# A change to a kernel

A Trainium2 kernel in raw Bass. Each change is traced through the code before it is run; then its result is given, and at the end why.

## The inputs

From the reference program:

~~~python
kernel_name = 'mk_audio_tower_d1_tok_audfeat256_r4_5776eb'
~~~

The reference program's inputs, by name, type and shape:

~~~text
x: float32 [8, 750, 64]
L0_tok_w_real: float32 [64, 64, 16]
L0_tok_w_imag: float32 [64, 64, 16]
L0_tok_phases: float32 [16]
L0_attn_W_ih_0: float32 [256, 64]
L0_attn_W_hh_0: float32 [256, 256]
L0_attn_b_ih_0: float32 [256]
L0_attn_b_hh_0: float32 [256]
L0_attn_W_ih_1: float32 [256, 256]
L0_attn_W_hh_1: float32 [256, 256]
L0_attn_b_ih_1: float32 [256]
L0_attn_b_hh_1: float32 [256]
L0_attn_fc_w: float32 [64, 256]
L0_attn_fc_b: float32 [64]
L0_ffn_w1s: float32 [255, 64]
L0_ffn_b1s: float32 [255]
L0_ffn_w2s: float32 [255, 64, 64]
L0_ffn_b2s: float32 [255, 64]
~~~

## The kernel

This version passes the check below. Parts that the changes do not touch are left out, as marked.

~~~python
import concourse.bass as bass
from concourse import mybir
from contextlib import ExitStack
F32 = mybir.dt.float32
F16 = mybir.dt.float16
BF16 = mybir.dt.bfloat16
I32 = mybir.dt.int32
ALU = mybir.AluOpType
ACT = mybir.ActivationFunctionType
AX = mybir.AxisListType
P = 128
B, SIN, CH, K = 8, 750, 64, 16
S = SIN - K + 1
NT = B * S
H = 256
KH, MH = H // P, H // P
C = 15
NCH = S // C
TT = C * B
XCOLS = (SIN - 1) * B
XQ = 4
GT = 7
GROUPS = NCH // GT
LEVELS = 8
NODES = 2 ** LEVELS - 1
INNER = NODES // 2
LEAVES = 2 ** (LEVELS - 1)
WROWS = CH + 1
WCOLS = LEVELS * CH
WIN = 64
NPAIR = -(-((NT + LEAVES * (WIN - 1)) // WIN) // 2)
NWIN = 2 * NPAIR
NSLOT = NWIN * WIN
RES, XP, PW, IDX = 0, CH, 2 * CH, 2 * CH + LEVELS
ROW = IDX + 1
NOBODY = 16384
WSCALE = 256.0
EPS = 1e-5
PI = 3.141592653589793
TWO_PI_HIGH = 6.28125
TWO_PI_LOW = 2 * PI - TWO_PI_HIGH
ROUND = 1.5 * 2 ** 23
NORM_LINKS = 4
MASK_LINKS = 13
N_POOL_SETUP = 26
WQ = 8
N_TABLE_DMAS = sum(1 + min(2 ** l, LEAVES >> l) for l in range(LEVELS))
assert NCH * C == S and GROUPS * GT == NCH and XCOLS % XQ == 0
def stages(c):
    return dict(rec0=c < NCH, rec1=0 <= c - 2 < NCH, fc=0 <= c - 3 < NCH, in1=0 <= c - 1 < NCH,
                in0=c + 1 < NCH, norm=0 <= c - 4 < NCH, path=0 <= c - 5 < NCH)
FIRST_FULL = 7
UNROLL = 4
ROUNDS = (NCH - 1 - FIRST_FULL) // UNROLL
def run_chunks(eng, chunk):
    for c in range(FIRST_FULL):
        chunk(c, c % 2, stages(c))
    with eng.Fori(0, ROUNDS) as j:
        for i in range(FIRST_FULL, FIRST_FULL + UNROLL):
            chunk(UNROLL * j + i, i % 2, stages(FIRST_FULL))
    for c in range(FIRST_FULL + UNROLL * ROUNDS, NCH + 5):
        chunk(c, c % 2, stages(c))
NB = 8
AHEAD = 5
HEAD = NB + NPAIR % NB
LOOPS = (NPAIR - HEAD) // NB - 1
def run_pairs(eng, pair):
    for w in range(HEAD):
        pair(w, w % NB, w // NB)
    with eng.Fori(0, LOOPS) as j:
        for i in range(HEAD, HEAD + NB):
            pair(NB * j + i, i % NB, j + i // NB)
    for w in range(HEAD + LOOPS * NB, NPAIR):
        pair(w, w % NB, w // NB)
def is_known(number, value):
    return isinstance(number, int) and number == value
def tile_of(t, tensor):
    return tensor[:, bass.ds(t, 1), :].rearrange("p a c -> p (a c)")
def tower(nc, xT, w_real, w_imag, phases, wih0, whh0, bih0, bhh0, wih1, whh1, bih1, bhh1,
          fcw, fcb, w1, b1, w2, b2, out):
    w_leaf = nc.dram_tensor("w_leaf", (LEAVES * WROWS, 2 * WCOLS), F16, kind="Internal").ap()
    sorted_in = nc.dram_tensor("sorted_in", (NSLOT, ROW), F32, kind="Internal").ap()
    with ExitStack() as ctx:
        def sb(name, shape, dt=F32):
            return ctx.enter_context(nc.sbuf_tensor(name, shape, dt))
        def sem(name):
            return ctx.enter_context(nc.semaphore(name))
# ... lines 88 to 111 left out
        ones_2 = sb("ones_2", [2, P], F16)
        w1_f = sb("w1_f", [P, NODES])
        b1_f = sb("b1_f", [1, NODES])
        b1_p = sb("b1_p", [1, 2, NODES], F16)
        w1_hi = sb("w1_hi", [P, NODES], F16)
        w1_lo = sb("w1_lo", [CH + 2, NODES], F16)
        w2_f = sb("w2_f", [P, 2, LEAVES // WQ * CH])
        w2_p = sb("w2_p", [P, LEAVES, 2, CH], F16)
# ... lines 120 to 122 left out
        before = sb("before", [TT, P], BF16)
# ... lines 124 to 127 left out
        mhalf = sb("mhalf", [TT, 1])
        descale = sb("descale", [TT, LEVELS])
        empty = sb("empty", [P, ROW])
        first_p = sb("first_p", [P, 1])
# ... lines 132 to 153 left out
        xbT = sb("xbT", [CH + 2, P], F16)
        sc = [sb(f"sc{q}", [TT, NODES]) for q in range(2)]
        mask = [sb(f"mask{q}", [TT, NODES]) for q in range(2)]
        right = sb("right", [TT, INNER])
        picked = sb("picked", [TT, NODES])
        plog = sb("plog", [TT, LEVELS])
        pws = sb("pws", [TT, LEVELS])
        over_xp = x_p[0:TT, :, :].rearrange("p a n -> p (a n)")
        mask_bf = over_xp[:, 0:NCH * LEAVES].bitcast(BF16).rearrange("p (t f) -> p t f", f=LEAVES)
        rk = sb("rk", [P, 2, LEAVES])
        rkm = sb("rkm", [TT, LEAVES])
# ... lines 165 to 180 left out
        def over_x2(rows, words):
            used[0] += words
            return x2[0:rows, used[0] - words:used[0]]
# ... lines 184 to 187 left out
        xsT = [w2_f[0:WROWS, 0, i * P:(i + 1) * P].bitcast(F16).rearrange("r (a n) -> r a n", a=2)
               for i in range(NB)]
        wl = [[w2_p[0:WROWS, (2 * i + h) * LEVELS:(2 * i + h + 1) * LEVELS, :, :] for h in range(2)]
              for i in range(NB)]
        assert used[0] <= XCOLS
        ix = sb("ix", [P, NB], I32)
        banks = [ctx.enter_context(nc.psum_tensor(f"bank{i}", [P, 512], F32)) for i in range(8)]
# ... lines 195 to 211 left out
        s_lo = [sem(f"h{l}_low_ready") for l in range(2)]
        s_fc, s_h2, s_bn, s_stat, s_xp, s_xrow, s_xpT, s_xpTc, s_sc, s_scc = [sem(n) for n in (
            "fc_done h2_ready bn_ready stats_ready xp_ready xrow_ready xp_transposed xpT_copied scores_done "
            "scores_copied").split()]
        s_mask, s_m7, s_lev, s_plog, s_pw, s_pws, s_rk, s_rkc, s_rkm, s_cnt, s_rankt, s_rank = [sem(n) for n in (
            "masks_ready leaf_mask_ready level_scores plog_ready pw_ready pw_scaled rank_done rank_copied "
            "rkm_ready cnt_ready rank_t_ready rank_ready").split()]
# ... lines 219 to 242 left out
        def _(sp):
# ... lines 244 to 262 left out
            sp.dma_start(b1_f[0:1, :], b1).then_inc(s_w1load, 16)
            sp.dma_start(b2_f[0:INNER, 0, :], b2[0:INNER, :]).then_inc(s_b2load, 16)
            sp.dma_start(b2_f[:, 1, :], b2[INNER:, :]).then_inc(s_b2load, 16)
            def path_matrices(g):
                n = LEAVES // WQ
                if g >= 2:
                    sp.wait_ge(s_w2p, g - 1)
                up = min(n, INNER - g * n)
                dst = w2_f[:, g % 2, :].rearrange("p (n o) -> p n o", o=CH)
                sp.dma_start(dst[0:CH, 0:up, :],
                             w2[g * n:g * n + up, :, :].rearrange("n d o -> d n o")).then_inc(s_w2load[g % 2], 16)
                sp.dma_start(dst[CH:P, :, :],
                             w2[INNER + g * n:INNER + (g + 1) * n, :, :].rearrange("n d o -> d n o")).then_inc(s_w2load[g % 2], 16)
            path_matrices(0)
            path_matrices(1)
# ... lines 278 to 290 left out
            table = w_leaf.rearrange("(f r) c -> r f c", r=WROWS)
            for l in range(LEVELS):
                last = l == LEVELS - 1
                n0, n, rep = (0 if last else 2 ** l - 1), 2 ** l, LEAVES >> l
                cols = slice(l * 2 * CH, (l + 1) * 2 * CH)
# ... lines 296 to 308 left out
            sp.wait_ge(s_leaves, 1)
            loaded = [None]
            def matrices(w, b, uses):
                if is_known(w, 0):
                    leaves = sp.value_load(pair_leaves[0:1, 0:1])
                elif b % 2:
                    loaded[0] = sp.value_load(four_leaves[0:1, bass.ds(NB // 2 * uses + (b - 1) // 2, 1)])
                    leaves = loaded[0] % LEAVES ** 2
                else:
                    leaves = loaded[0] // LEAVES ** 2
                if not is_known(uses, 0):
                    sp.wait_ge(s_y, w - NB + 1)
                for h, leaf in enumerate((leaves % LEAVES, leaves // LEAVES)):
                    sp.dma_start(wl[b][h].rearrange("r l a o -> r (l a o)"),
                                 w_leaf[bass.ds(leaf * WROWS, WROWS), :]).then_inc(s_wl[b], 16)
            def load(w, b, uses):
                if not is_known(uses, 0):
                    matrices(w, b, uses)
            for b in range(NB):
# ... lines 328 to 330 left out
        def _(pool):
            done = [0]
            def setup(ins):
                done[0] += 1
                ins.then_inc(s_pool, 1)
                pool.wait_ge(s_pool, done[0])
# ... lines 337 to 352 left out
            setup(pool.memset(first_p[:, :], 0.0))
            setup(pool.affine_select(out=first_p[:, :], in_=first_p[:, :], compare_op=ALU.not_equal, fill=1.0,
                                     base=0, pattern=[[-1, 1]], channel_multiplier=1))
            setup(pool.memset(eps_t[:, :], EPS))
            setup(pool.memset(mhalf[:, :], -0.5))
            setup(pool.memset(descale[:, :], 1 / WSCALE))
            setup(pool.memset(empty[:, :], 0.0))
            setup(pool.memset(empty[:, IDX:IDX + 1].bitcast(I32), NOBODY))
            setup(pool.memset(cnt[:, :], 0.0))
            for q in range(2):
                setup(pool.memset(mask[q][:, 0:1], 1.0))
            setup(pool.iota(win_no[:, :], pattern=[[1, NWIN]], base=0, channel_multiplier=0,
                            allow_small_or_imprecise_dtypes=True))
            setup(pool.iota(xrow[:, :, IDX:IDX + 1].bitcast(I32), pattern=[[TT, NCH], [1, 1]], base=0,
                            channel_multiplier=1))
            assert done[0] == N_POOL_SETUP, done[0]
            step = [0]
            def link(ins):
                step[0] += 1
                ins.then_inc(s_w2s, 1)
                pool.wait_ge(s_w2s, step[0])
            pool.wait_ge(s_b2load, 32)
            for half, rows in ((0, slice(0, INNER)), (1, slice(0, P))):
                link(pool.tensor_scalar(b2_f[rows, half, :], b2_f[rows, half, :], WSCALE, None, ALU.mult))
                link(pool.tensor_copy(b2_p[rows, half, 0, :], b2_f[rows, half, :]))
                last = pool.tensor_tensor(b2_p[rows, half, 1, :], b2_f[rows, half, :], b2_p[rows, half, 0, :],
                                          ALU.subtract)
                if half == 0:
                    link(last)
            last.then_inc(s_b2p, 1)
            pool.wait_ge(s_b2p, 1)
            n = LEAVES // WQ
            for g in range(WQ):
                pool.wait_ge(s_w2load[g % 2], 32 * (g // 2 + 1))
                parts = [(P, n)] if g < WQ - 1 else [(P, n - 1), (None, 1)]
                for m, (rows_n, k) in enumerate(parts):
                    rows = slice(0, P) if rows_n else slice(CH, P)
                    k0 = 0 if rows_n else n - 1
                    src = w2_f[rows, g % 2, k0 * CH:(k0 + k) * CH].rearrange("p (n o) -> p n o", o=CH)
                    dst = w2_p[rows, g * n + k0:g * n + k0 + k, :, :]
                    link(pool.tensor_scalar(src, src, WSCALE, None, ALU.mult))
                    link(pool.tensor_copy(dst[:, :, 0, :], src))
                    last = pool.tensor_tensor(dst[:, :, 1, :], src, dst[:, :, 0, :], ALU.subtract)
                    if m < len(parts) - 1:
                        link(last)
                last.then_inc(s_w2p, 1)
                pool.wait_ge(s_w2p, g + 1)
            def norm(t, q):
                step = [0]
                def link(ins):
                    step[0] += 1
                    ins.then_inc(s_norm_link, 1)
                    pool.wait_ge(s_norm_link, t * NORM_LINKS + step[0])
                pool.wait_ge(s_stat, t + 1)
                link(pool.tensor_tensor(rs2[:, :], mv[:, 1:2], eps_t[:, :], ALU.add))
                link(pool.tensor_tensor(rs2[:, :], rs2[:, :], mhalf[:, :], ALU.pow))
                link(pool.tensor_tensor(d2[:, :], tile_of(t, xrow)[:, RES:XP], mv[:, 0:1].broadcast_to([TT, CH]),
                                        ALU.subtract))
                link(pool.tensor_tensor(xn[:, :], d2[:, :], rs2[:, :].broadcast_to([TT, CH]), ALU.mult))
                pool.sem_inc(s_passed, 1)
                pool.tensor_copy(xp[:, 0, :], xn[:, :]).then_inc(s_xp, 1)
                pool.wait_ge(s_xp, 2 * t + 1)
                pool.tensor_tensor(xp[:, 1, :], xn[:, :], xp[:, 0, :], ALU.subtract).then_inc(s_xp, 1)
                pool.wait_ge(s_xp, 2 * t + 2)
                pool.sem_inc(s_passed, 1)
                pool.tensor_copy(tile_of(t, xrow)[:, XP:PW].bitcast(F16),
                                 xp[:, :, :].rearrange("p a c -> p (a c)")).then_inc(s_xrow, 1)
                assert step[0] == NORM_LINKS
            def masks(t, q):
                step = [0]
                def link(ins):
                    step[0] += 1
                    ins.then_inc(s_mask_link, 1)
                    pool.wait_ge(s_mask_link, t * MASK_LINKS + step[0])
                pool.wait_ge(s_scc, t + 1)
                pool.sem_inc(s_passed, 1)
                link(pool.tensor_scalar(right[:, :], sc[q][:, 0:INNER], 0.0, None, ALU.is_gt))
                for l in range(LEVELS - 1):
                    a, n = 2 ** l - 1, 2 ** l
                    kids = mask[q][:, 2 * n - 1:4 * n - 1].rearrange("p (n t) -> p n t", t=2)
                    yes = pool.tensor_tensor(kids[:, :, 1], mask[q][:, a:a + n], right[:, a:a + n], ALU.mult)
                    link(yes)
                    no = pool.tensor_tensor(kids[:, :, 0], mask[q][:, a:a + n], kids[:, :, 1], ALU.subtract)
                    if l < LEVELS - 3:
                        link(no)
                    else:
                        no.then_inc(s_mask, 1)
                        if l == LEVELS - 3:
                            pool.wait_ge(s_mask, 2 * t + 1)
                pool.wait_ge(s_mask, 2 * t + 2)
                pool.tensor_copy(tile_of(t, mask_bf), mask[q][:, INNER:NODES]).then_inc(s_m7, 1)
                assert step[0] == MASK_LINKS, step[0]
            def ranks(t, q):
                pool.wait_ge(s_rkc, t + 1)
                if not (isinstance(t, int) and t == 0):
                    pool.wait_ge(s_rank, t)
                pool.tensor_tensor(rkm[:, :], rk[0:TT, 0, :], cnt[0:TT, :], ALU.add).then_inc(s_rkm, 1)
                pool.wait_ge(s_rkm, t + 1)
                pool.tensor_tensor(cnt[:, :], cnt[:, :], rk[:, 1, :], ALU.add).then_inc(s_cnt, 1)
                pool.wait_ge(s_cnt, t + 1)
            def chunk(c, q, on):
                if on["norm"]:
                    norm(c - 4, q)
                if on["path"]:
                    ranks(c - 5, 1 - q)
                if on["norm"]:
                    masks(c - 4, q)
            pool.wait_ge(s_x1, GROUPS)
            run_chunks(pool, chunk)
            for i in range(NB):
                pool.memset(xsT[i][CH:WROWS, 0, :], 1.0).then_inc(s_pool, 1)
            pool.wait_ge(s_pool, N_POOL_SETUP + NB)
            pool.wait_ge(s_fill, 16)
            pool.wait_ge(s_pws, NCH)
            pool.wait_ge(s_xrow, NCH)
            for t in range(NCH):
                if t % 7 == 0:
                    pool.wait_ge(s_pos, t // 7 + 1)
                pool.indirect_dma_start(sorted_in, bass.IndirectOffsetOnAxis(ap=pos[:, t:t + 1], axis=0),
                                        xrow[:, t, :], None).then_inc(s_scat, 16)
            def store(w, b, uses):
                pool.wait_ge(s_ixc, w + 1)
                pool.wait_ge(s_o, w + 1)
                pool.sem_inc(s_passed, 1)
                pool.indirect_dma_start(out, bass.IndirectOffsetOnAxis(ap=ix[:, b:b + 1], axis=0), os_[b], None,
                                        bounds_check=NT - 1, oob_is_err=False).then_inc(s_out[b], 16)
            run_pairs(pool, store)
            for b in range(NB):
                pool.wait_ge(s_out[b], 16 * len(range(b, NPAIR, NB)))
        @block.vector
        def _(dve):
            v = nc.vector
            chain = [0]
            def link(ins):
                chain[0] += 1
                ins.then_inc(s_dchain, 1)
                dve.wait_ge(s_dchain, chain[0])
            dve.wait_ge(s_wc, 64)
            link(v.tensor_scalar(trig[:, 0, :], ph[:, :], PI / 2, None, ALU.add))
            link(v.tensor_copy(trig[:, 1, :], ph[:, :]))
            link(v.tensor_scalar(turns[:, :, :], trig[:, :, :], 1 / (2 * PI), ROUND, ALU.mult, ALU.add))
            link(v.tensor_scalar(turns[:, :, :], turns[:, :, :], ROUND, None, ALU.subtract))
            link(v.scalar_tensor_tensor(trig[:, :, :], turns[:, :, :], -TWO_PI_HIGH, trig[:, :, :],
                                        ALU.mult, ALU.add))
            link(v.scalar_tensor_tensor(trig[:, :, :], turns[:, :, :], -TWO_PI_LOW, trig[:, :, :],
                                        ALU.mult, ALU.add))
            v.tensor_scalar(trig[:, :, :], trig[:, :, :], 3.1415925, -3.1415925, ALU.min, ALU.max).then_inc(s_trig, 1)
            dve.wait_ge(s_sin, 1)
            for k in range(K // 2):
                link(v.tensor_scalar(wtmp[:, k, :], wi[:, k, :], trig[:, 1, k:k + 1], None, ALU.mult))
                link(v.scalar_tensor_tensor(wc[:, k, :], wr[:, k, :], trig[:, 0, k:k + 1], wtmp[:, k, :],
                                            ALU.mult, ALU.subtract))
            link(v.tensor_scalar(wc_p[:, :, 0, :], wc[:, :, :], WSCALE, None, ALU.mult))
            v.scalar_tensor_tensor(wc_p[:, :, 1, :], wc[:, :, :], WSCALE, wc_p[:, :, 0, :],
                                   ALU.mult, ALU.subtract).then_inc(s_wconv, 1)
            for i in range(XQ):
                part = slice(i * XCOLS // XQ, (i + 1) * XCOLS // XQ)
                dve.wait_ge(s_xhi, i + 1)
                v.tensor_tensor(x_p[:, 1, part], x2[:, part], x_p[:, 0, part], ALU.subtract).then_inc(s_xlo, 1)
            dve.wait_ge(s_wload, 16 * 11)
            dve.wait_ge(s_w1load, 48)
            link(v.tensor_tensor(bias_s[0:1, 0, :], bias_f32[0:1, 0, :], bias_f32[0:1, 1, :], ALU.add))
            v.tensor_tensor(bias_s[0:1, 1, :], bias_f32[0:1, 2, :], bias_f32[0:1, 3, :], ALU.add).then_inc(s_bias, 1)
            for g in range(GROUPS):
                rows = xrow[:, GT * g:GT * (g + 1), RES:XP]
                dve.wait_ge(s_hc, g + 1)
                for i in range(GT):
                    stats = v.bn_stats(stg[:, i, :], rows[:, i, :])
                link(stats)
                for i in range(GT):
                    stats = v.bn_aggr(mvg[:, i, :], stg[:, i, :])
                link(stats)
                v.tensor_scalar(var[:, :], mvg[:, :, 1], EPS, None, ALU.add).then_inc(s_vare, 1)
                link(v.tensor_tensor(xng[:, :, :], rows, mvg[:, :, 0:1].broadcast_to([TT, GT, CH]), ALU.subtract))
                dve.wait_ge(s_srt, g + 1)
                link(v.reciprocal(rcp[:, :], srt[:, :]))
                link(v.scalar_tensor_tensor(newton[:, :], rcp[:, :], -0.5, var[:, :], ALU.mult, ALU.mult))
                link(v.tensor_tensor(newton[:, :], newton[:, :], rcp[:, :], ALU.mult))
                link(v.scalar_tensor_tensor(rcp[:, :], newton[:, :], 1.5, rcp[:, :], ALU.add, ALU.mult))
                link(v.tensor_tensor(xng[:, :, :], xng[:, :, :], rcp[:, :].unsqueeze(2).broadcast_to([TT, GT, CH]),
                                     ALU.mult))
                if g >= 2:
                    dve.wait_ge(s_tr1, g - 1)
                link(v.tensor_copy(xpg[:, g % 2, :, 0, :], xng[:, :, :]))
                v.tensor_tensor(xpg[:, g % 2, :, 1, :], xng[:, :, :], xpg[:, g % 2, :, 0, :],
                                ALU.subtract).then_inc(s_xpg, 1)
                if g == 0:
                    for n, (hi, lo, full) in enumerate(weights):
                        dve.wait_ge(s_whi, n + 1)
                        lo = v.scalar_tensor_tensor(lo, full[0:lo.shape[0]], WSCALE, hi[0:lo.shape[0]], ALU.mult, ALU.subtract)
                    lo.then_inc(s_split, 1)
            def low(l, c, k, q):
                dve.wait_ge(s_hi[l], c * C + k + 1)
                col = slice(k * B, (k + 1) * B)
                v.tensor_tensor(h_lo[l][:, q, :, col], h_f[l][:, :, :], h_hi[l][:, q, :, col],
                                ALU.subtract).then_inc(s_lo[l], 1)
            def norm(k, t, q):
                if k == 0:
                    dve.wait_ge(s_fc, t + 1)
                    row = tile_of(t, xrow)[:, RES:XP]
                    v.scalar_tensor_tensor(row, p_fc[0:TT, 0:CH], 1 / WSCALE, row, ALU.mult, ALU.add).then_inc(s_h2, 1)
                elif k == 1:
                    dve.wait_ge(s_h2, t + 1)
                    dve.sem_inc(s_passed, 1)
                    v.bn_stats(st[:, :], tile_of(t, xrow)[:, RES:XP]).then_inc(s_bn, 1)
                elif k == 2:
                    dve.wait_ge(s_bn, t + 1)
                    if not (isinstance(t, int) and t == 0):
                        dve.wait_ge(s_xp, 2 * t)
                    dve.sem_inc(s_passed, 1)
                    v.bn_aggr(mv[:, :], st[:, :]).then_inc(s_stat, 1)
            def path(k, t, q):
                l = k - 4
                if 0 <= l < LEVELS:
                    if l == 0:
                        dve.wait_ge(s_mask, 2 * t + 2)
                        if not (isinstance(t, int) and t == 0):
                            dve.wait_ge(s_pw, t)
                    nodes = slice(2 ** l - 1, 2 ** (l + 1) - 1)
                    v.tensor_tensor_reduce(out=picked[:, nodes], in0=mask[q][:, nodes], in1=sc[q][:, nodes],
                                           scale=1.0, scalar=0.0, op0=ALU.mult, op1=ALU.add,
                                           accum_out=plog[:, l:l + 1]).then_inc(s_lev, 1)
                elif k == 12:
                    dve.wait_ge(s_lev, t * LEVELS + LEVELS)
                    v.scalar_tensor_tensor(plog[:, :], plog[:, :], -1.0, plog[:, :], ALU.mult, ALU.max).then_inc(s_plog, 1)
                elif k == 13:
                    dve.wait_ge(s_rkm, t + 1)
                    v.tensor_tensor_reduce(out=rkr[:, :], in0=rkm[:, :], in1=mask[q][:, INNER:NODES], scale=1.0,
                                           scalar=0.0, op0=ALU.mult, op1=ALU.add,
                                           accum_out=rank_t[:, :]).then_inc(s_rankt, 1)
                elif k == 14:
                    dve.wait_ge(s_rankt, t + 1)
                    v.tensor_tensor(rank[:, bass.ds(t, 1)], rank_t[:, :], rank_t[:, :], ALU.max).then_inc(s_rank, 1)
                    dve.wait_ge(s_pw, t + 1)
                    v.tensor_tensor(tile_of(t, xrow)[:, PW:IDX], pws[:, :], descale[:, :], ALU.mult).then_inc(s_pws, 1)
            def chunk(c, q, on):
                for k in range(C):
                    if on["rec0"]:
                        low(0, c, k, q)
                    if on["norm"]:
                        norm(k, c - 4, q)
                    if on["rec1"]:
                        low(1, c - 2, k, q)
                    if on["path"]:
                        path(k, c - 5, 1 - q)
            run_chunks(dve, chunk)
            dve.wait_ge(s_cnt, NCH)
            link(v.tensor_scalar(wins[:, :], cnt[:, :], float(WIN - 1), None, ALU.add))
            link(v.tensor_copy(cnt_i, wins[:, :]))
            link(v.tensor_scalar(cnt_i, cnt_i, WIN.bit_length() - 1, None, ALU.arith_shift_right))
            link(v.tensor_copy(wins[:, :], cnt_i))
            link(v.tensor_copy(cums[:, 0, :], wins[:, :]))
            a, d = 0, 1
            while d < LEAVES:
                v.tensor_copy(cums[:, 1 - a, 0:d], cums[:, a, 0:d])
                link(v.tensor_tensor(cums[:, 1 - a, d:], cums[:, a, d:], cums[:, a, 0:LEAVES - d], ALU.add))
                a, d = 1 - a, 2 * d
            v.tensor_tensor(base, cums[:, a, :], wins[:, :], ALU.subtract).then_inc(s_cum, 1)
            dve.wait_ge(s_cum, 1)
            link(v.tensor_scalar(base, base, float(WIN), None, ALU.mult))
            def slots(g):
                tiles = slice(7 * g, 7 * g + 7)
                link(v.tensor_tensor(posm[:, :, :], mask_bf[:, tiles, :],
                                     base[0:TT, :].unsqueeze(1).broadcast_to([TT, 7, LEAVES]), ALU.mult))
                link(v.tensor_reduce(posb[:, tiles], posm[:, :, :], AX.X, ALU.add))
                v.tensor_tensor(pos[:, tiles], posb[:, tiles], rank[:, tiles], ALU.add).then_inc(s_pos, 1)
            slots(0)
            dve.wait_ge(s_cumT, 1)
            link(v.tensor_copy(cumT[:, :], p_tr[:, 0:1]))
            v.tensor_scalar(past, win_no[:, :], cumT[:, 0:1], None, ALU.is_ge).then_inc(s_past, 1)
            dve.wait_ge(s_leafp, 1)
            link(v.tensor_scalar(leaf_of[0:1, :, :].rearrange("p w h -> p (w h)"), p_sc[0:1, 0:NWIN],
                                 float(LEAVES - 1), None, ALU.min))
            link(v.scalar_tensor_tensor(pair_leaves[0:1, :], leaf_of[0:1, :, 1], float(LEAVES), leaf_of[0:1, :, 0],
                                        ALU.mult, ALU.add))
            link(v.tensor_scalar(four_leaves, pair_leaves[0:1, 2::2], 14, None, ALU.logical_shift_left))
            v.tensor_tensor(four_leaves, four_leaves, pair_leaves[0:1, 1::2], ALU.bitwise_or).then_inc(s_leaves, 1)
            for g in range(1, NCH // 7):
                slots(g)
            def weigh(w, b, uses):
                dve.wait_ge(s_y, w + 1)
                dve.wait_ge(s_xs[b], uses * 16 + 16)
                v.tensor_tensor(work[b][:, 0:WCOLS].rearrange("p (l o) -> p l o", l=LEVELS),
                                p_y[b % 2][:, :].rearrange("p (l o) -> p l o", l=LEVELS),
                                xs[b][:, PW:IDX].unsqueeze(2).broadcast_to([P, LEVELS, CH]),
                                ALU.mult).then_inc(s_prod, 1)
            def pair(w, b, uses):
                if not is_known(w, NPAIR - 1):
                    weigh(w + 1, (b + 1) % NB, uses + (b + 1) // NB)
                dve.wait_ge(s_prod, w + 1)
                if not is_known(uses, 0):
                    dve.wait_ge(s_out[b], uses * 16)
                v.tensor_reduce(os_[b], work[b][:, 0:WCOLS + CH].rearrange("p (l o) -> p o l", l=LEVELS + 1),
                                AX.X, ALU.add).then_inc(s_o, 1)
            weigh(0, 0, 0)
            run_pairs(dve, pair)
        @block.scalar
        def _(act):
            a = nc.scalar
            act.wait_ge(s_trig, 1)
            a.activation(trig[:, :, :], trig[:, :, :], ACT.Sin).then_inc(s_sin, 1)
            a.preload_act_table_set("sqrt_and_others")
            for i in range(XQ):
                part = slice(i * XCOLS // XQ, (i + 1) * XCOLS // XQ)
                act.wait_ge(s_x[i], 32)
                a.activation(x_p[:, 0, part], x2[:, part], ACT.Copy).then_inc(s_xhi, 1)
            act.wait_ge(s_wload, 16 * 11)
            act.wait_ge(s_w1load, 48)
            act.wait_ge(s_bias, 1)
            for hi, lo, full in weights:
                a.activation(hi, full, ACT.Copy, scale=WSCALE).then_inc(s_whi, 1)
            def copy_conv(g):
                act.wait_ge(s_conv, GT * (g + 1))
                a.activation(xrow[:, GT * g:GT * (g + 1), RES:XP],
                             p_conv[g % 2][0:TT, 0:GT * CH].rearrange("p (g c) -> p g c", c=CH),
                             ACT.Copy, scale=1 / WSCALE).then_inc(s_hc, 1)
            copy_conv(0)
            for g in range(GROUPS):
                act.wait_ge(s_vare, g + 1)
                a.activation(srt[:, :], var[:, :], ACT.Sqrt).then_inc(s_srt, 1)
                if g + 1 < GROUPS:
                    copy_conv(g + 1)
                act.wait_ge(s_tr1, g + 1)
                tok = slice(g * GT * TT, (g + 1) * GT * TT)
                a.activation(x1b[0:CH, tok], p_x1T[g % 2][0:CH, 0:GT * TT], ACT.Copy)
                a.activation(x1s[:, tok], p_x1T[g % 2][:, 0:GT * TT], ACT.Copy).then_inc(s_x1, 1)
            a.preload_act_table_set("gelu_and_others")
            def tanh(l, c, k, q):
                act.wait_ge(s_mm[l], c * C + k + 1)
                col = slice(k * B, (k + 1) * B)
                z = pre[l][q][:, 0:MH * TT].rearrange("p (m n) -> p m n", m=MH)[:, :, col]
                a.activation(h_f[l][:, :, :], z, ACT.Tanh, scale=1 / WSCALE)
                a.activation(h_hi[l][:, q, :, col], z, ACT.Tanh, scale=1 / WSCALE).then_inc(s_hi[l], 1)
            def norm(k, t, q):
                if k == 7:
                    act.wait_ge(s_xpT, t + 1)
                    a.activation(xbT[0:CH, 0:TT], p_trh[0:CH, 0:TT], ACT.Copy)
                    a.activation(xpT[:, 0:TT], p_trh[:, 0:TT], ACT.Copy).then_inc(s_xpTc, 1)
                elif k == 10:
                    act.wait_ge(s_sc, t + 1)
                    a.activation(sc[q][:, :], p_sc[0:TT, 0:NODES], ACT.Copy).then_inc(s_scc, 1)
            def path(k, t, q):
                if k == 6:
                    act.wait_ge(s_rk, t + 1)
                    a.activation(rk[:, :, :].rearrange("p a c -> p (a c)"), p_rk[:, 0:2 * LEAVES],
                                 ACT.Copy).then_inc(s_rkc, 1)
                elif k == 13:
                    act.wait_ge(s_plog, t + 1)
                    if not (isinstance(t, int) and t == 0):
                        act.wait_ge(s_pws, t)
                    a.activation(pws[:, :], plog[:, :], ACT.Gelu, scale=1 / WSCALE).then_inc(s_pw, 1)
            def chunk(c, q, on):
                for k in range(C):
                    if on["rec0"]:
                        tanh(0, c, k, q)
                    if on["path"]:
                        path(k, c - 5, 1 - q)
                    if on["rec1"]:
                        tanh(1, c - 2, k, q)
                    if on["norm"]:
                        norm(k, c - 4, q)
            run_chunks(act, chunk)
            def rows(w, b):
                act.dma_start(xs[b], sorted_in[bass.ds(w * P, P), :]).then_inc(s_xs[b], 16)
            def pair(w, b, uses):
                act.wait_ge(s_xt, w + 1)
                if not is_known(uses, 0):
                    act.wait_ge(s_y, w - NB + 1)
                a.activation(xsT[b][0:CH, 0, :], p_xT[b % 2][0:CH, 0:P], ACT.Copy)
                a.activation(xsT[b][0:CH, 1, :], p_xT[b % 2][CH:P, 0:P], ACT.Copy).then_inc(s_xtc, 1)
                if not is_known(uses, 0):
                    act.wait_ge(s_out[b], uses * 16)
                a.activation(ix[:, b:b + 1], xs[b][:, IDX:IDX + 1].bitcast(I32), ACT.Copy).then_inc(s_ixc, 1)
                if isinstance(w, int) and w + AHEAD >= NPAIR:
                    return
                if not (isinstance(w, int) and w + AHEAD < NB):
                    act.wait_ge(s_o, w + AHEAD - NB + 1)
                    act.wait_ge(s_ixc, w + AHEAD - NB + 1)
                rows(w + AHEAD, (b + AHEAD) % NB)
            act.wait_ge(s_scat, 16 * NCH)
            for b in range(AHEAD):
                rows(b, b)
            run_pairs(act, pair)
        @block.tensor
        def _(pe):
            mm = nc.tensor.matmul
            pe.wait_ge(s_wconv, 1)
            pe.wait_ge(s_pool, 3)
            def conv(g):
                end = (g + 1) * GT * TT + (K - 2) * B
                pe.wait_ge(s_xlo, -(-end * XQ // XCOLS))
                if g >= 2:
                    pe.wait_ge(s_hc, g - 1)
                for i in range(GT):
                    z = p_conv[g % 2][:, i * CH:(i + 1) * CH]
                    for k in range(K // 2):
                        at = (g * GT + i) * TT + 2 * k * B
                        cols = slice(at, at + P)
                        mm(z, x_p[:, 0, cols], wc_p[:, k, 0, :], start=(k == 0), stop=False)
                        mm(z, x_p[:, 0, cols], wc_p[:, k, 1, :], start=False, stop=False)
                        last = mm(z, x_p[:, 1, cols], wc_p[:, k, 0, :], start=False, stop=(k == K // 2 - 1))
                    last.then_inc(s_conv, 1)
            conv(0)
            for g in range(GROUPS):
                if g + 1 < GROUPS:
                    conv(g + 1)
                pe.wait_ge(s_xpg, g + 1)
                if g >= 2:
                    pe.wait_ge(s_x1, g - 1)
                for i in range(GT):
                    last = nc.tensor.transpose(p_x1T[g % 2][:, i * TT:(i + 1) * TT],
                                               xpg[:, g % 2, i, :, :].rearrange("p a c -> p (a c)"),
                                               ident_h[0:TT, 0:TT])
                last.then_inc(s_tr1, 1)
            def shared(z, w, x, start=False):
                return mm(z, w, x, start=start, stop=True, skip_group_check=True)
            def in0(n, q, piece):
                m, j = divmod(piece, 2)
                z, ms = pre[0][q][:, m * TT:(m + 1) * TT], slice(m * P, (m + 1) * P)
                cols = bass.ds(n * TT, TT)
                if j == 0:
                    shared(z, wih0_hi[:, ms], x1s[:, cols], start=(piece == 0))
                else:
                    last = shared(z, wih0_lo[:, ms], x1b[:, cols])
                    if m == MH - 1 and isinstance(n, int) and n == 0:
                        last.then_inc(s_mm[0], 1)
            def in1(n, q, piece):
                m, j = divmod(piece, 7)
                z, ms = pre[1][q][:, m * TT:(m + 1) * TT], slice(m * P, (m + 1) * P)
                if j < 6:
                    k, (p, h) = j // 3, ((0, h_hi), (0, h_lo), (1, h_hi))[j % 3]
                    shared(z, wih1_p[:, p, k * H + m * P:k * H + (m + 1) * P], h[0][:, q, k, 0:TT],
                           start=(piece == 0))
                else:
                    last = shared(z, bias1_2[:, ms], ones_2[:, 0:TT])
                    if m == MH - 1 and isinstance(n, int) and n == 0:
                        last.then_inc(s_mm[1], 1)
            def fc(t, q, piece):
                z = p_fc[:, 0:CH]
                if piece == 0 and not (isinstance(t, int) and t == 0):
                    pe.wait_ge(s_h2, t)
                if piece < 6:
                    k, (p, h) = piece // 3, ((0, h_hi), (0, h_lo), (1, h_hi))[piece % 3]
                    mm(z, h[1][:, q, k, :], fc_p[:, p, k * CH:(k + 1) * CH], start=(piece == 0), stop=False)
                else:
                    mm(z, ones_2[:, :], fcb_2[:, :], start=False, stop=True).then_inc(s_fc, 1)
            def turn(t):
                pe.wait_ge(s_xp, 2 * t + 2)
                nc.tensor.transpose(p_trh[:, 0:TT], xp[:, :, :].rearrange("p a c -> p (a c)"),
                                    ident_h[0:TT, 0:TT]).then_inc(s_xpT, 1)
            def scores(t, piece):
                half, part = divmod(piece, 2)
                nodes = slice(half * P, min((half + 1) * P, NODES))
                if part == 0:
                    if piece == 0:
                        pe.wait_ge(s_xpTc, t + 1)
                    mm(p_sc[:, nodes], xpT[:, :], w1_hi[:, nodes], start=True, stop=False)
                else:
                    last = mm(p_sc[:, nodes], xbT[:, :], w1_lo[:, nodes], start=False, stop=True)
                    if half:
                        last.then_inc(s_sc, 1)
            def ranks(t, piece):
                m7 = tile_of(t, mask_bf)
                if piece == 0:
                    pe.wait_ge(s_m7, t + 1)
                    mm(p_rk[:, 0:LEAVES], before[:, :], m7, start=True, stop=True)
                else:
                    mm(p_rk[:, LEAVES:2 * LEAVES], ones_bf[:, :], m7, start=True, stop=True).then_inc(s_rk, 1)
            def side(n, c, q, on):
                if n < 4:
                    if on["in0"]:
                        in0(c + 1, 1 - q, n)
                elif n in (9, 11):
                    if on["path"]:
                        ranks(c - 5, (n - 9) // 2)
                elif n == 12:
                    if on["norm"]:
                        turn(c - 4)
                elif 16 <= n < 20:
                    if on["norm"]:
                        scores(c - 4, n - 16)
                elif n < 25:
                    if on["in1"]:
                        in1(c - 1, 1 - q, n - 4 - (n > 9) - (n > 11) - (n > 12) - 4 * (n > 19))
                elif on["fc"]:
                    first = 2 * (n - 25)
                    for piece in range(first, min(first + 2, 7)):
                        fc(c - 3, 1 - q, piece)
            def recur(l, c, k, q):
                if k == 0 and isinstance(c, int) and c == 0:
                    return
                w = (whh0_p, whh1_p)[l]
# ... lines 845 to 857 left out
                last.then_inc(s_mm[l], 1)
            def chunk(c, q, on):
                if on["in1"] and not on["rec0"]:
                    pe.wait_ge(s_hi[0], S)
                    pe.wait_ge(s_lo[0], S)
                if on["fc"] and not on["rec1"]:
                    pe.wait_ge(s_hi[1], S)
                    pe.wait_ge(s_lo[1], S)
                for k in range(C):
                    if on["rec0"]:
                        recur(0, c, k, q)
                    if k:
                        side(2 * k - 1, c, q, on)
                    if on["rec1"]:
                        recur(1, c - 2, k, q)
                    side(2 * k, c, q, on)
            pe.wait_ge(s_pool, N_POOL_SETUP)
            pe.wait_ge(s_split, 1)
# ... lines 876 to 885 left out
            def flip(w, b, uses):
                pe.wait_ge(s_xs[b], uses * 16 + 16)
                if not (isinstance(w, int) and w < 2):
                    pe.wait_ge(s_xtc, w - 1)
                pe.sem_inc(s_passed, 1)
                nc.tensor.transpose(p_xT[b % 2][:, 0:P], xs[b][:, XP:PW].bitcast(F16), ident_h[:, :]).then_inc(s_xt, 1)
            def pair(w, b, uses):
                if not is_known(w, NPAIR - 1):
                    flip(w + 1, (b + 1) % NB, uses + (b + 1) // NB)
                pe.wait_ge(s_xtc, w + 1)
                pe.wait_ge(s_wl[b], uses * 32 + 32)
                if not (isinstance(w, int) and w < 2):
                    pe.wait_ge(s_prod, w - 1)
                for part, rows, x_part in ((0, WROWS, 0), (1, WROWS, 0), (0, CH, 1)):
                    for h in range(2):
                        z = p_y[b % 2][h * WIN:(h + 1) * WIN, :].rearrange("p (l o) -> p l o", l=LEVELS)
                        last = mm(z, xsT[b][0:rows, x_part, h * WIN:(h + 1) * WIN], wl[b][h][0:rows, :, part, :],
                                  start=(part == 0 and x_part == 0), stop=(x_part == 1))
                last.then_inc(s_y, 1)
            flip(0, 0, 0)
            run_pairs(pe, pair)
def kernel(x, L0_tok_w_real, L0_tok_w_imag, L0_tok_phases, L0_attn_W_ih_0, L0_attn_W_hh_0,
# ... lines 908 to 912 left out
    def taps(w):
        return np.asarray(w).transpose(2, 1, 0).reshape(K // 2, 2, CH, CH).transpose(1, 2, 0, 3).reshape(P, K // 2, CH)
    laid_out = {
# ... lines 916 to 929 left out
        "w1": np.asarray(L0_ffn_w1s).T,
        "b1": np.asarray(L0_ffn_b1s).reshape(1, NODES),
        "w2": np.asarray(L0_ffn_w2s),
        "b2": np.asarray(L0_ffn_b2s),
# ... lines 934 to 936 left out
    for name, a in laid_out.items():
        a = np.ascontiguousarray(a)
        arrays[name + "_dram"] = a
        args.append(nc.dram_tensor(name + "_dram", a.shape, mybir.dt.from_np(a.dtype), kind="ExternalInput").ap())
    args.append(nc.dram_tensor("out_dram", (NT, CH), F32, kind="ExternalOutput").ap())
# ... lines 942 to 946 left out
~~~

## The check

Each version is built for the chip and then run in the instruction-level simulator with its race detector on. The run must end, and the outputs must be finite and agree with the reference within bounds. A version can fail by a data race, a semaphore race, a deadlock, NaN or inf, wrong values, a read of memory that it has not written, or a refusal by the build. The simulator fills memory that was never written with NaN and refuses most reads of bytes that still belong to an earlier tile.

## Change 1, to the kernel above

~~~diff
--- before.py
+++ after.py
@@ -455,7 +455,7 @@
                     norm(c - 4, q)
                 if on["path"]:
                     ranks(c - 5, 1 - q)
-                if on["norm"]:
+                if on["norm"] and on["rec1"]:
                     masks(c - 4, q)
             pool.wait_ge(s_x1, GROUPS)
             run_chunks(pool, chunk)
@@ -585,6 +585,17 @@
                     v.tensor_tensor(rank[:, bass.ds(t, 1)], rank_t[:, :], rank_t[:, :], ALU.max).then_inc(s_rank, 1)
                     dve.wait_ge(s_pw, t + 1)
                     v.tensor_tensor(tile_of(t, xrow)[:, PW:IDX], pws[:, :], descale[:, :], ALU.mult).then_inc(s_pws, 1)
+            def masks(t, q):
+                dve.wait_ge(s_scc, t + 1)
+                dve.wait_ge(s_m7, t)
+                link(v.tensor_scalar(right[:, :], sc[q][:, 0:INNER], 0.0, None, ALU.is_gt))
+                for l in range(LEVELS - 1):
+                    a, n = 2 ** l - 1, 2 ** l
+                    kids = mask[q][:, 2 * n - 1:4 * n - 1].rearrange("p (n t) -> p n t", t=2)
+                    link(v.tensor_tensor(kids[:, :, 1], mask[q][:, a:a + n], right[:, a:a + n], ALU.mult))
+                    link(v.tensor_tensor(kids[:, :, 0], mask[q][:, a:a + n], kids[:, :, 1], ALU.subtract))
+                v.tensor_copy(tile_of(t, mask_bf), mask[q][:, INNER:NODES]).then_inc(s_m7, 1)
+                dve.sem_inc(s_mask, 2)
             def chunk(c, q, on):
                 for k in range(C):
                     if on["rec0"]:
@@ -595,6 +606,8 @@
                         low(1, c - 2, k, q)
                     if on["path"]:
                         path(k, c - 5, 1 - q)
+                if on["norm"] and not on["rec1"]:
+                    masks(c - 4, q)
             run_chunks(dve, chunk)
             dve.wait_ge(s_cnt, NCH)
             link(v.tensor_scalar(wins[:, :], cnt[:, :], float(WIN - 1), None, ALU.add))
~~~

### Trace

1. Hunks.
 - Hunk 1 (Pool `chunk`): `masks(c - 4, q)` now also needs `on["rec1"]`. It touches `right`, `mask[q]`, `mask_bf`, `s_mask`, `s_m7`, `s_mask_link`, and the Pool wait on `s_scc`.
 - Hunk 2 (vector): a new `masks(t, q)` does the same arithmetic through `link` on `s_dchain`, with waits on `s_scc` and `s_m7`. Its last copy increments `s_m7`, followed by `dve.sem_inc(s_mask, 2)`.
 - Hunk 3 (vector `chunk`): it is called after the `k` loop when `norm` holds and `rec1` does not.

2. Which chunks move? S = 735 and C = 15, so NCH = 49. `norm` holds for c = 4..52, `rec1` for c = 2..50. Only c = 51 (t = 47, q = 1) and c = 52 (t = 48, q = 0) move. ROUNDS = (48 - 7)//4 = 10, so the loop covers c = 7..46 and the tail c = 47..53 is unrolled. The Python counter in `link` is therefore never traced inside `Fori`. Pool covers t = 0..46, so each tile is masked once.

3. Arithmetic and operands. For l = 6, n = 64, `kids` is columns 127..254, as before. All operands start at partition 0 in SBUF, so VectorE has no quadrant mismatch. Every step is linked, which supplies the same-engine wait the Trainium skill's VectorE page demands for a read after write. The last copy reads `mask[q]` after the last link. `right`, `sc`, `mask` and `mask_bf` are outer names, and column 0 of `mask` was set to 1.0 in setup. Values are unchanged.

4. Can the counts on `s_mask` and `s_m7` be met out of order? Pool leaves `s_mask` = 94 and `s_m7` = 47 after t = 46. DVE first passes `dve.wait_ge(s_m7, t)` with 47, and that last Pool copy was issued after Pool's own `wait_ge(s_mask, 94)`. DVE then makes `s_m7` 48 and `s_mask` 96; t = 48 gives 49 and 98. `path(0 of levels)` asks for 96 at t = 47 and 98 at t = 48. The sequencer-only `sem_inc` could run ahead of an unfinished instruction, but the final `link` has already waited for the last mask write; only the copy is outstanding, and that has its own `s_m7`. Increments from the two engines are ordered, so these semaphores hold.

5. Deadlock at c = 51? DVE reaches `masks(47)` after `path(14, 46)`. It needs `s_scc` 48: ACT at k = 10, after PE `scores(47)`, after `turn(47)`, after Pool `norm(47)`, which needs only `s_stat` 48 from DVE k = 2. Pool `ranks(46)` needs `s_rkc` 47, from PE on `s_m7` 47, made by Pool in chunk 50. None of these waits for `masks(47)`. At c = 52, PE `ranks(47)` needs `s_m7` 48, already produced at the end of DVE chunk 51; c = 53 likewise uses 49. No cycle appears.

6. Buffers of the moved block. `right` and `mask[1]` were last used by Pool before `s_m7` 47 and by DVE `path(45)`, whose results were waited for through `s_lev` and `s_rankt`. `sc[1]` is read after `s_scc` 48. The late reads of `mask_bf` in `slots` follow `s_cnt` 49, which comes through PE's reading of every tile.

7. The block removed from Pool took waits with it. Did Pool's `s_scc` wait guard `xp`? `norm(48)` rewrites `xp`, read by PE `turn(47)`. Pool now waits `s_stat` 49, which DVE issues in chunk 52 after passing `s_scc` 48. That covers it.

8. The removed block also stood after `ranks` in Pool's stream, so `s_m7` for tile t used to follow everything in `ranks(t - 1)`. Who relied on that? ACT rewrites `rk` in `path` k = 6, after `act.wait_ge(s_rk, t + 1)` alone. Pool reads `rk` twice: `rk[0:TT, 0, :]` in the add to `rkm`, then `rk[:, 1, :]` in `pool.tensor_tensor(cnt[:, :], cnt[:, :], rk[:, 1, :], ALU.add).then_inc(s_cnt, 1)`. Formerly: `pool.wait_ge(s_cnt, t + 1)`, then `masks`, then `s_m7`, then PE `ranks`, then `s_rk`, then ACT's write. That chain ordered both reads.

9. The new chain for tile 47: DVE `masks(47)` gives `s_m7` 48, PE `ranks(47)` gives `s_rk` 48, ACT overwrites `rk`. What does DVE know of Pool's `ranks(46)`? In `path` k = 13 it passed `dve.wait_ge(s_rkm, t + 1)` = 47, which closes the first read only. The `cnt` add is issued after `pool.wait_ge(s_rkm, 47)` and signals `s_cnt` 47, on which DVE waits only after `run_chunks`, for 49.

10. Is another edge hidden? `s_scc` 48 descends from Pool `norm(47)`, which precedes `ranks(46)`. `s_rankt` is DVE's own; `s_pw` 47 comes from ACT through `s_plog`; `s_m7` 47 predates chunk 51. PE in chunk 52 runs nothing for n < 9 (`in0`, `in1`, `rec0`, `rec1` are off), and `turn(48)`, which would bring in `norm(48)` and so `s_cnt` 47, is n = 12, after both `ranks` pieces. ACT's first action in chunk 52 is k = 6. So Pool's read of `rk[:, 1, :]` for t = 46 and ACT's write of `rk` for t = 47 have no ordering. The architecture page of the Trainium skill says engines run in parallel and are ordered only by semaphores, so elapsed time is no substitute.

11. A second occurrence: `masks(48)` follows `s_rkm` 48 and `s_scc` 49, the latter from Pool `norm(48)` before `ranks(47)`. Pool's `cnt` add for 47 is again unordered with ACT's write for 48. In PSUM, `p_rk` is safe: `s_rkm` 47 implies `s_rkc` 47, so ACT's read precedes PE's rewrite.

12. Weighing. Mask values, counts and progress hold. The gap is `rk[:, 1, :]`: the moved block used to publish `s_m7` behind `s_cnt`, and now publishes it behind `s_rkm` only. In time the fifteen DVE steps probably let the add finish, so values would probably be right, but a detector that asks for an ordering should report Pool's read against ACT's write around chunk 52. The omitted lines are not needed for this. Forecast: a data race.

Verdict before the run: it fails with a data race (chance of passing: 10 in 100).

### Result

The version failed with a data race.

~~~text
RaceCondition: Single-core race (core 0)
WRITE(rk) without proper synchronization with prior op READ(rk) which is Pool instruction #1246, but this WRITE is only synchronized with Pool instructions through #1245.
Prior Instruction I-1872 :  PL TensorTensor wait:S[rkm_ready]>=47 out=[dt.float32@cnt_set:[[128, 128], [1, 128]]] in=[dt.float32@cnt_set:[[128, 128], [1, 128]], dt.float32@rk_set+128:[[256, 128], [1, 128]]] op=AluOpType.add  update:S[cnt_ready]++1
Current Instruction I-5984 : ACT Activation wait:S[rank_done]>=48 out=[dt.float32@rk_set:[[256, 128], [1, 256]]] in=[dt.float32@bank7_set:[[512, 128], [1, 256]], 0, 1, 0] func=ActivationFunctionType.Copy  update:S[rank_copied]++1
~~~

## Trying a fix

Steps 8 to 10 already found this. ACT I-5984 (S[rank_done]>=48) writes `rk` while Pool I-1872 (S[rkm_ready]>=47), instruction #1246, may still be reading it; the chain reaches only #1245. Step 11's tile 48 needs the same edge: `s_cnt` at t before `s_m7`.

~~~diff
--- before.py
+++ after.py
@@ -589,4 +589,5 @@
                 dve.wait_ge(s_scc, t + 1)
                 dve.wait_ge(s_m7, t)
+                dve.wait_ge(s_cnt, t)
                 link(v.tensor_scalar(right[:, :], sc[q][:, 0:INNER], 0.0, None, ALU.is_gt))
                 for l in range(LEVELS - 1):
~~~

With `s_cnt` at 47 and 48 awaited before the two moved blocks, each `s_m7` follows Pool's second read of `rk`, so PE's `s_rk` and ACT's write do too. Pool reaches those counts through `s_rkc` and `s_rank` values made before the waiting block, so no cycle forms. Pool raises `s_cnt` again only after its own wait for the earlier count, so the new wait has no uncounted racing increment. The main risk is a second race hidden behind this one. Chance of passing: 88 in 100.

The patched version passed the check.

The pass confirms, in the simulator, that the wait closes the reported race and hides no second failure; the patched version was not run on a chip. It cures the fault and keeps both masks on the vector engine. Placed at the head, it also holds the fifteen linked steps behind Pool's `cnt` add, giving up that overlap. Only the last copy, which raises `s_m7`, needs it; a wait just before that copy is untested.

## Why change 1 failed

The deciding rule is that engines are ordered by semaphores alone, and a wait on `s_rkm` covers only the first of Pool's two reads of `rk`. Before the change, `pool.wait_ge(s_cnt, t + 1)` stood ahead of `masks` in Pool's own stream and so protected both reads.

On a chip the hazard is real, because the architecture page of the Trainium skill calls unsynchronised concurrent access a real hazard. Fifteen linked vector steps and a copy lie in ACT's path, so wrong values are unlikely, though nothing prevents them (not run).

The trace in hindsight. Step 10 decided it, building on the chain in steps 8 and 9: it showed that no hidden edge brings `s_cnt` 47 to ACT before its `rk` write.

The recount agrees: moved tiles 47 and 48, `s_mask` 94 to 96 to 98, `s_m7` 47 to 49, fifteen links, unrolled tail c = 47..53.

Step 11's second occurrence, tile 48 against the `cnt` add of tile 47, is not in the message. The patched version does not have it, since its wait then asks for `s_cnt` 48; no run showed that occurrence alone.

The passing result also bears out, for the simulator, the closures on deadlock and mask values. Step 12's guess that values would probably be right in the failing version is not tested.

To carry over. When a block moves to another engine, list what its place in the old engine's program order published through its semaphores, and follow each consumer back to every earlier read of a reused buffer. A wait on the increment of the first of two reads does not cover the second.
